# A change to a kernel

A Trainium2 kernel in Tile for eight cores. Each change is traced through the code before it is run; then its result is given, and at the end why.

## The inputs

From the reference program:

~~~python
kernel_name = 'mk_hybrid_d1_jaxref_r8_0c0990'
~~~

The reference program's inputs, by name, type and shape, before any split over the cores:

~~~text
L0_attn_a_x: bfloat16 [32, 256, 128]
L0_attn_a_Wq: bfloat16 [128, 128]
L0_attn_a_bq: bfloat16 [128]
L0_attn_a_Wk: bfloat16 [128, 16]
L0_attn_a_bk: bfloat16 [16]
L0_attn_a_Wv: bfloat16 [128, 16]
L0_attn_a_bv: bfloat16 [16]
L0_attn_a_Wo: bfloat16 [128, 128]
L0_attn_a_bo: bfloat16 [128]
L0_attn_b_Wqkv: bfloat16 [384, 128]
L0_attn_b_Wproj: bfloat16 [128, 128]
L0_attn_b_bproj: bfloat16 [128]
L0_ffn_W_exp: bfloat16 [128, 512]
L0_ffn_b_exp: bfloat16 [512]
L0_ffn_up_weights: bfloat16 [9, 256, 2, 2]
L0_ffn_up_bias: bfloat16 [512]
L0_ffn_down_weights: bfloat16 [9, 256, 2, 2]
L0_ffn_W_con: bfloat16 [512, 128]
L0_ffn_b_con: bfloat16 [128]
L0_ffn_down_bias: bfloat16 [128]
~~~

## The kernel

This version passes the check below.

~~~python
import numpy as np
import ml_dtypes
import concourse.bass as bass
from contextlib import ExitStack
from concourse import mybir
from concourse.libnrt import PhysicalAddress, get_dma_mask_from_physical, logical_to_physical_core_id
BF = mybir.dt.bfloat16
F32 = mybir.dt.float32
ACT = mybir.ActivationFunctionType
ALU = mybir.AluOpType
AX = mybir.AxisListType
NB = 4
T = 256
NTOK = NB * T
NEG = -1.0e30
SHIFT = 24.0
OK_LO, OK_HI = 1.0e-30, 1.0e30
LN_EPS = 1e-5
ATT_EPS = 1e-6
def input_shard_spec():
    return {"L0_attn_a_x": (("core_a", "core_b", "hbm"), None, None)}
def _consts():
    p = np.arange(128)
    cols = {}
    cols["I"] = np.eye(128)
    cols["C"] = np.eye(128) - 1.0 / 128
    cols["I4"] = (p[:, None] % 32 == p[None, :] % 32).astype(np.float64)
    ta = p % 32
    ua = np.arange(64)
    ok = (ua[None, :] >= ta[:, None]) & (ua[None, :] < ta[:, None] + 32)
    ma = np.where(ok, -SHIFT / 4, NEG)
    cols["MA"] = np.concatenate([ma, ma], axis=1)
    bm = (p[:, None] // 8 == p[None, :] // 8).astype(np.float64)
    cols["BM"] = np.concatenate([bm, bm], axis=1)
    perm = np.zeros((128, 128))
    for r in range(4):
        for j in range(4):
            for d in range(8):
                perm[(4 * r + j) * 8 + d, j * 32 + r * 8 + d] = 1.0
    cols["PERM"] = perm
    val = np.ones((128, 4))
    val[0:16, 0] = 0.0
    val[112:128, 3] = 0.0
    cols["VAL"] = val
    cols["OD"] = np.full((128, 1), 1.0 / 128)
    cols["AV"] = np.full((128, 128), 1.0 / 128)
    offs, arrs, o = {}, [], 0
    for k, a in cols.items():
        offs[k] = (o, a.shape[1])
        o += a.shape[1]
        arrs.append(a)
    return offs, np.concatenate(arrs, axis=1).astype(ml_dtypes.bfloat16)
def _rep():
    r = np.zeros((64, 7, 2, 128))
    for st in range(7):
        s = 1 << st
        for q in range(128):
            r[q % s, st, (q >> st) & 1, q] = 1.0
    return r.astype(ml_dtypes.bfloat16)
def mk(ap, dims, off=0):
    return bass.AP(ap.tensor, ap.offset + off, [list(ap.ap[0])] + [list(d) for d in dims])
def kernel(tc, ins, outs):
    nc = tc.nc
    g = lambda n: ins["L0_" + n][(slice(None),) * len(ins["L0_" + n].shape)]
    x_in = g("attn_a_x")
    out = outs[0][:, :, :]
    V, S, P, PE, SP = nc.vector, nc.scalar, nc.gpsimd, nc.tensor, nc.sync
    pid = nc.partition_id()
    offs, carr = _consts()
    ctab = nc.inline_tensor(carr, name="ctab")
    zer = nc.inline_tensor(np.zeros((1, 3584), ml_dtypes.bfloat16), name="zer")
    def run(gens):
        live = [[ge, d] for ge, d in gens]
        while live:
            for it in list(live):
                if it[1] > 0:
                    it[1] -= 1
                    continue
                try:
                    next(it[0])
                except StopIteration:
                    live.remove(it)
    def two(ge):
        for i, _ in enumerate(ge):
            if i % 2:
                yield
    with ExitStack() as es:
        cp = es.enter_context(tc.sbuf_pool(name="cp", bufs=1))
        wk = es.enter_context(tc.sbuf_pool(name="wk", bufs=4))
        psA = es.enter_context(tc.psum_pool(name="psA", bufs=4))
        psB = es.enter_context(tc.psum_pool(name="psB", bufs=4))
        def bank():
            return psB.tile([128, 512], F32, name="bank")
        def bankb():
            return psB.tile([128, 1024], BF, name="bank")
        def sbank():
            return psA.tile([128, 512], F32, name="sbank")
        mm = PE.matmul
        bs = ExitStack()
        bs.enter_context(tc.block(schedule_with_timeline_sim=True))
        xt = cp.tile([128, NB, 2, 128], BF, name="xt")
        xf = x_in.rearrange("b (p t) d -> p b t d", t=2)
        cst = cp.tile([128, carr.shape[1]], BF, name="cst")
        wq = cp.tile([128, 128], BF, name="wq")
        wkv = cp.tile([128, 32], BF, name="wkv")
        wo = cp.tile([128, 128], BF, name="wo")
        wqkv = cp.tile([128, 3, 128], BF, name="wqkv")
        wpr = cp.tile([128, 128], BF, name="wpr")
        wex = cp.tile([128, 512], BF, name="wex")
        wcn = cp.tile([128, 4, 128], BF, name="wcn")
        rowq = cp.tile([1, 4, 128], BF, name="rowq")
        rowk = cp.tile([1, 128], BF, name="rowk")
        rowo = cp.tile([1, 128], BF, name="rowo")
        rowp = cp.tile([1, 128], BF, name="rowp")
        row2 = cp.tile([2, 128], BF, name="row2")
        rowf = cp.tile([8, 128], BF, name="rowf")
        bvb = cp.tile([128, 16], BF, name="bvb")
        ones = cp.tile([2, 512], BF, name="ones")
        mhalf = cp.tile([128, 2], F32, name="mhalf")
        P.memset(mhalf[:], -0.5)
        S.preload_act_table_set("natural_log_exp_and_others")
        V.memset(rowq[:], 0.0)
        V.memset(rowk[:], 0.0)
        V.memset(ones[:], 1.0)
        one_row = ones[0:1, :]
        onesf = cp.tile([128, 512], BF, name="onesf")
        V.memset(onesf[:], 1.0)
        def warm(n):
            w = bank()
            for _ in range(n):
                mm(w[:], lhsT=onesf[:, 0:128], rhs=onesf[:], start=True, stop=True)
        warm(14)
        SP.dma_start(out=xt[:, 0], in_=xf[:, 0])
        S.dma_start(out=wq[:], in_=g("attn_a_Wq")[:, :])
        SP.dma_start(out=cst[:], in_=ctab[:])
        S.dma_start(out=wkv[:, 0:16], in_=g("attn_a_Wk")[:, :])
        SP.dma_start(out=xt[:, 1:4], in_=xf[:, 1:4])
        S.dma_start(out=wkv[:, 16:32], in_=g("attn_a_Wv")[:, :])
        bq = g("attn_a_bq")
        SP.dma_start(out=rowq[:].rearrange("o j (r s) -> o j r s", r=4)[:, :, :, 0:8],
                     in_=bq[:].rearrange("(r j d) -> j r d", r=4, j=4).unsqueeze(0))
        bk = g("attn_a_bk")
        for e in range(2):
            SP.dma_start(out=rowk[:].rearrange("o (g e s) -> o g e s", g=2, e=2)[:, :, e, 0:8],
                         in_=bk[:].rearrange("(g d) -> g d", g=2).unsqueeze(0))
        SP.dma_start(out=bvb[:], in_=g("attn_a_bv")[:].unsqueeze(0).to_broadcast([128, 16]))
        SP.dma_start(out=wo[:], in_=g("attn_a_Wo")[:, :])
        SP.dma_start(out=rowo[:], in_=g("attn_a_bo")[:].unsqueeze(0))
        def cn(name, rows=slice(0, 128)):
            o, n = offs[name]
            return cst[rows, o:o + n]
        I, C, I4, MA, BM, PERM, VAL, OD, AV = (cn(k) for k in
            ("I", "C", "I4", "MA", "BM", "PERM", "VAL", "OD", "AV"))
        rep = cp.tile([64, 7, 2, 128], BF, name="rep")
        SP.dma_start(out=rep[:], in_=nc.inline_tensor(_rep(), name="reptab")[:, :, :, :])
        tabs = {}
        for nm in ("up", "down"):
            w = g("ffn_%s_weights" % nm)
            for st in range(6, -1, -1):
                nb, s = 256 >> st, 1 << st
                t = cp.tile([s, nb, 4], BF, name="tab_%s%d" % (nm, st))
                SP.dma_start(out=t[:], in_=w[st].rearrange("(n s) i j -> s n (i j)", s=s))
                tabs[nm, st] = t
            v7 = cp.tile([128, 2, 4], BF, name="v7_" + nm)
            v8 = cp.tile([128, 2, 4], BF, name="v8_" + nm)
            SP.dma_start(out=v7[:], in_=w[7].rearrange("(n s) i j -> s n (i j)", s=128))
            SP.dma_start(out=v8[:], in_=w[8].rearrange("(n s) i j -> s n (i j)", s=128))
            tabs[nm, 7], tabs[nm, 8] = v7, v8
            if nm == "up":
                SP.dma_start(out=wex[:], in_=g("ffn_W_exp")[:, :])
        SP.dma_start(out=wcn[:], in_=g("ffn_W_con")[:, :].rearrange("(c p) d -> p c d", p=128))
        SP.dma_start(out=rowf[0:4, :], in_=g("ffn_b_exp")[:].rearrange("(c p) -> c p", p=128))
        SP.dma_start(out=rowf[4:8, :], in_=g("ffn_up_bias")[:].rearrange("(c p) -> c p", p=128))
        SP.dma_start(out=row2[0:1, :], in_=g("ffn_b_con")[:].unsqueeze(0))
        SP.dma_start(out=row2[1:2, :], in_=g("ffn_down_bias")[:].unsqueeze(0))
        SP.dma_start(out=rowp[:], in_=g("attn_b_bproj")[:].unsqueeze(0))
        SP.dma_start(out=wqkv[:], in_=g("attn_b_Wqkv")[:, :].rearrange("(k e) c -> e k c", e=128))
        SP.dma_start(out=wpr[:], in_=g("attn_b_Wproj")[:, :])
        xnt = cp.tile([128, NB, 2, 128], BF, name="xnt")
        mv = cp.tile([128, NB, 2, 2], F32, name="mv")
        rs1 = cp.tile([128, NB, 2], F32, name="rs1")
        def ln1(b):
            for t in range(2):
                st = wk.tile([128, 6], F32, name="bst")
                V.bn_stats(out=st[:], in_=xt[:, b, t, :])
                V.bn_aggr(out=mv[:, b, t, :], in_=st[:])
            V.tensor_scalar(out=rs1[:, b, :], in0=mv[:, b, :, 1], scalar1=LN_EPS, scalar2=None, op0=ALU.add)
            P.tensor_tensor(out=rs1[:, b, :], in0=rs1[:, b, :], in1=mhalf[:], op=ALU.pow)
        def ln1n(b):
            for t in range(2):
                V.tensor_scalar(out=xnt[:, b, t, :], in0=xt[:, b, t, :], scalar1=mv[:, b, t, 0:1],
                                scalar2=rs1[:, b, t:t + 1], op0=ALU.subtract, op1=ALU.mult)
        wqp = cp.tile([128, 4, 128], BF, name="wqp")
        wkp = cp.tile([128, 128], BF, name="wkp")
        Kp = [cp.tile([128, T + 32], BF, name="Kp%d" % b) for b in range(NB)]
        XN = [cp.tile([128, T + 32], BF, name="XN%d" % b) for b in range(NB)]
        V2 = [cp.tile([128, 4, 2, 18], BF, name="V2_%d" % b) for b in range(NB)]
        V.memset(wqp[:], 0.0)
        V.memset(wkp[:], 0.0)
        ln1(0)
        def presets(b):
            P.memset(mk(XN[b][:], [[T + 16, 2], [1, 16]]), 0.0)
            P.memset(mk(Kp[b][:], [[T + 16, 2], [1, 16]]), 0.0)
            P.memset(V2[b][:], 0.0)
            P.memset(mk(V2[b][0:64], [[18, 8]], 8), 1.0)
            P.memset(mk(V2[b][64:128], [[18, 8]], 17), 1.0)
        presets(0)
        V.tensor_copy(out=mk(wqp[:, 0, :], [[128, 4], [32, 4], [1, 8]]),
                      in_=mk(wq[:], [[8, 4], [32, 4], [1, 8]]))
        V.tensor_copy(out=mk(wkp[:], [[64, 2], [32, 2], [1, 8]]),
                      in_=mk(wkv[:], [[8, 2], [0, 2], [1, 8]]))
        ln1n(0)
        for b in range(1, NB):
            ln1(b)
            presets(b)
        bcolA = cp.tile([128, 8], F32, name="bcolA")
        bvm = cp.tile([128, 4, 16], BF, name="bvm")
        wop = cp.tile([128, 128], BF, name="wop")
        m1 = cp.tile([128, 1], F32, name="m1")
        P.memset(m1[:], -1.0)
        epsc = cp.tile([128, 1], F32, name="epsc")
        P.memset(epsc[:], ATT_EPS)
        epsl = cp.tile([128, 1], F32, name="epsl")
        P.memset(epsl[:], LN_EPS)
        mhalf4 = cp.tile([128, 4], F32, name="mhalf4")
        P.memset(mhalf4[:], -0.5)
        def setup_a():
            pb = bank()
            for k in range(4):
                mm(pb[:, k:k + 1], lhsT=rowq[:, k, :], rhs=one_row[:, 0:1], start=True, stop=True)
            mm(pb[:, 4:5], lhsT=rowk[:], rhs=one_row[:, 0:1], start=True, stop=True)
            mm(pb[:, 5:6], lhsT=rowo[:], rhs=one_row[:, 0:1], start=True, stop=True)
            V.tensor_copy(out=bcolA[:, 0:6], in_=pb[:, 0:6])
            V.tensor_tensor(out=bvm[:], in0=mk(bvb[:], [[0, 4], [1, 16]]), in1=mk(VAL, [[1, 4], [0, 16]]), op=ALU.mult)
        def setup_o():
            pb = bank()
            mm(pb[:, 0:128], lhsT=PERM, rhs=wo[:], start=True, stop=True)
            S.copy(out=wop[:], in_=pb[:, 0:128])
        def layernorm(xTb, xn_out, dve):
            p1 = bank()
            mm(p1[:, 0:T], lhsT=C, rhs=xTb, start=True, stop=True)
            sq = wk.tile([128, T], BF, name="sq")
            if dve:
                xc = wk.tile([128, T], BF, name="xc")
                V.tensor_copy(out=xc[:], in_=p1[:, 0:T])
                V.tensor_tensor(out=sq[:], in0=xc[:], in1=xc[:], op=ALU.mult)
            else:
                S.activation(out=sq[:], in_=p1[:, 0:T], func=ACT.Square)
            yield
            for t in range(2):
                mm(p1[:, T + t:T + t + 1], lhsT=sq[:, t * 128:(t + 1) * 128], rhs=OD, start=True, stop=True)
            vv = wk.tile([128, 2], F32, name="vv")
            V.tensor_scalar(out=vv[:], in0=p1[:, T:T + 2], scalar1=LN_EPS, scalar2=None, op0=ALU.add)
            rs = wk.tile([128, 2], BF, name="rs")
            P.tensor_tensor(out=rs[:], in0=vv[:], in1=mhalf[:], op=ALU.pow)
            yield
            yield
            p3 = bank()
            for t in range(2):
                mm(p3[:, t * 128:(t + 1) * 128], lhsT=mk(rs[:, t:t + 1], [[0, 128]]), rhs=I, start=True, stop=True)
            V.tensor_tensor(out=xn_out, in0=xTb, in1=p3[:, 0:T], op=ALU.mult)
            yield
        def keep_warm(n):
            if n:
                w = sbank()
                for _ in range(n):
                    mm(w[:, 0:T], lhsT=onesf[:, 0:128], rhs=onesf[:, 0:T], start=True, stop=True)
        def lnpair(xp, xn_out, on_act):
            p1 = bank()
            mm(p1[:], lhsT=C, rhs=xp, start=True, stop=True)
            if not on_act:
                keep_warm(6)
            sq = wk.tile([128, 512], BF, name="sq2")
            S.activation(out=sq[:], in_=p1[:], func=ACT.Square)
            yield
            p2 = bank()
            for t in range(4):
                mm(p2[:, t:t + 1], lhsT=sq[:, t * 128:(t + 1) * 128], rhs=OD, start=True, stop=True)
            rs = wk.tile([128, 4], BF, name="rs4")
            vv = wk.tile([128, 4], F32, name="vv4")
            if on_act:
                S.activation(out=vv[:], in_=p2[:, 0:4], func=ACT.Ln, bias=epsl[:])
                S.activation(out=rs[:], in_=vv[:], func=ACT.Exp, scale=-0.5)
            else:
                V.tensor_scalar(out=vv[:], in0=p2[:, 0:4], scalar1=LN_EPS, scalar2=None, op0=ALU.add)
                P.tensor_tensor(out=rs[:], in0=vv[:], in1=mhalf4[:], op=ALU.pow)
            yield
            if not on_act:
                keep_warm(6)
            p3 = bank()
            for h in range(2):
                for t in (2 * h, 2 * h + 1):
                    mm(p3[:, t * 128:(t + 1) * 128], lhsT=mk(rs[:, t:t + 1], [[0, 128]]), rhs=I, start=True, stop=True)
                V.tensor_tensor(out=xn_out[:, h * T:(h + 1) * T], in0=xp[:, h * T:(h + 1) * T], in1=p3[:, h * T:(h + 1) * T],
                                op=ALU.mult)
            yield
        def four(name):
            t = cp.tile([128, NB, T], BF, name=name)
            return t, [t[:, b, :] for b in range(NB)]
        (_, x1), (x2a, x2), (x3a, x3) = four("x1"), four("x2"), four("x3")
        (xn1, xn1b), (xn2, xn2b), (xn3, xn3b) = four("xn1"), four("xn2"), four("xn3")
        yo = cp.tile([128, NB, 2, 128], BF, name="yo")
        rall = cp.tile([128, NB, 32], F32, name="rall")
        mine = cp.tile([1, 1], F32, name="mine")
        fall = cp.tile([1, 8, 1], F32, name="fall")
        flag = cp.tile([1, 1], mybir.dt.int32, name="flag")
        def check():
            rf = rall[:].rearrange("p b n -> p (b n)")
            cl = cp.tile([128, NB * 32], F32, name="cl")
            V.tensor_scalar(out=cl[:], in0=rf, scalar1=OK_LO, scalar2=OK_HI, op0=ALU.max, op1=ALU.min)
            eq = cp.tile([128, NB * 32], BF, name="eq")
            V.tensor_tensor(out=eq[:], in0=cl[:], in1=rf, op=ALU.is_equal)
            pc = bank()
            mm(pc[0:1, 0:NB * 32], lhsT=onesf[:, 0:1], rhs=eq[:], start=True, stop=True)
            ct = cp.tile([1, 1], F32, name="ct")
            V.tensor_reduce(out=ct[:], in_=pc[0:1, 0:NB * 32], axis=AX.X, op=ALU.min)
            V.tensor_scalar(out=mine[:], in0=ct[:], scalar1=127.5, scalar2=None, op0=ALU.is_lt)
        def attn_a(b, slow=False):
            if b and not slow:
                ln1n(b)
            pb = bank()
            for t in range(2):
                mm(mk(pb[:], [[2, 128]], t), lhsT=xnt[:, b, t, :], rhs=I, start=True, stop=True)
            xn = XN[b][:, 16:16 + T]
            S.copy(out=xn, in_=pb[:, 0:T])
            if b == 0 and not slow:
                setup_a()
            yield
            Q = wk.tile([128, 1024], BF, name="Q")
            for h in range(2):
                pq = bank()
                for j in range(2):
                    mm(pq[:, j * T:(j + 1) * T], lhsT=wqp[:, 2 * h + j, :], rhs=xn, start=True, stop=True)
                if h == 0:
                    V.tensor_tensor(out=mk(Q[:], [[32, 2], [128, 8], [1, 32]], 64 * h),
                                    in0=mk(pq[:], [[T, 2], [32, 8], [1, 32]]),
                                    in1=mk(bcolA[:, 2 * h:2 * h + 1], [[1, 2], [0, 8], [0, 32]]), op=ALU.add)
                else:
                    for j in range(2):
                        S.activation(out=mk(Q[:], [[128, 8], [1, 32]], 64 * h + 32 * j),
                                     in_=mk(pq[:], [[32, 8], [1, 32]], j * T), func=ACT.Identity,
                                     bias=bcolA[:, 2 * h + j:2 * h + j + 1])
            pk = bank()
            mm(pk[:, 0:T], lhsT=wkp[:], rhs=xn, start=True, stop=True)
            S.activation(out=Kp[b][:, 16:16 + T], in_=pk[:, 0:T], func=ACT.Identity, bias=bcolA[:, 4:5])
            yield
            pv = bank()
            for n in range(8):
                m, e = n // 2, n % 2
                mm(pv[64 * e:64 * e + 64, m * 16:m * 16 + 16], lhsT=XN[b][:, 32 * n:32 * n + 64],
                   rhs=wkv[:, 16:32], start=True, stop=True)
            for e in range(2):
                r_ = slice(64 * e, 64 * e + 64)
                V.tensor_tensor(out=mk(V2[b][r_], [[36, 4], [18, 2], [1, 8]], 9 * e),
                                in0=pv[r_, 0:64].rearrange("p (m g d) -> p m g d", m=4, g=2),
                                in1=bvm[r_].rearrange("p m (g d) -> p m g d", g=2), op=ALU.add)
            if b == 0 and not slow:
                setup_o()
            mx = wk.tile([128, 4, 8], BF, name="mx") if slow else None
            rr = [slice(32 * r, 32 * r + 32) for r in range(4)]
            for h in range(2 if slow else 0):
                yield
                R2 = (2 * h, 2 * h + 1)
                pa = {r: sbank() for r in R2}
                for r in R2:
                    mm(pa[r][:], lhsT=I4, rhs=mk(MA, [[0, 8], [1, 64]]), start=True, stop=True)
                for n in range(8):
                    for r in R2:
                        mm(pa[r][:, n * 64:(n + 1) * 64], lhsT=Q[rr[r], 128 * n:128 * n + 128],
                           rhs=Kp[b][rr[r], 32 * n:32 * n + 64], start=False, stop=True, skip_group_check=True)
                for r in R2:
                    V.tensor_reduce(out=mx[:, r, :], in_=pa[r][:].rearrange("p (n u) -> p n u", n=8),
                                    axis=AX.X, op=ALU.max, negate=True)
            PT = wk.tile([128, 4, 512], BF, name="PT")
            for h in range(2):
                yield
                R2 = (2 * h, 2 * h + 1)
                ps = {r: sbank() for r in R2}
                for r in R2:
                    mm(ps[r][:], lhsT=MA, rhs=mk(I4, [[0, 4], [1, 128]]), start=True, stop=True)
                for n in range(8):
                    m, e = n // 2, n % 2
                    for r in R2:
                        mm(ps[r][64 * e:64 * e + 64, m * 128:(m + 1) * 128], lhsT=Kp[b][rr[r], 32 * n:32 * n + 64],
                           rhs=Q[rr[r], 128 * n:128 * n + 128], start=False, stop=True, skip_group_check=True)
                for r in R2:
                    for n in range(8 if slow else 0):
                        m, e = n // 2, n % 2
                        mm(ps[r][64 * e:64 * e + 64, m * 128:(m + 1) * 128], lhsT=mk(mx[:, r, n:n + 1], [[0, 64]]),
                           rhs=I, start=False, stop=True, skip_group_check=True)
                    ex = S.activation(out=PT[:, r, :], in_=ps[r][:], func=ACT.Exp)
            A["exp"].append(ex.ins)
            yield
            po = (sbank if b >= 3 else bank)()
            for r in range(4):
                for m in range(4):
                    mm(mk(po[:], [[36, 2], [1, 9]], m * 72 + r * 9), lhsT=PT[:, r, m * 128:(m + 1) * 128],
                       rhs=V2[b][:, m, r // 2, :], start=True, stop=True)
            ri = rall[:, b, :]
            V.reciprocal(out=ri, in_=mk(po[:], [[9, 32]], 8))
            on = wk.tile([128, 32, 8], BF, name="on")
            V.tensor_tensor(out=on[:], in0=mk(po[:], [[9, 32], [1, 8]]), in1=mk(ri, [[1, 32], [0, 8]]), op=ALU.mult)
            oT = wk.tile([128, T], BF, name="oT")
            V.transpose(out=oT[:], in_=on[:].rearrange("p n d -> p (n d)"))
            yield
            py = (sbank if b >= 3 else bank)()
            mm(py[:, 0:T], lhsT=wop[:], rhs=oT[:], start=True, stop=True)
            for t in range(2):
                mm(mk(py[:], [[2, 128]], t), lhsT=xt[:, b, t, :], rhs=I, start=False, stop=True, skip_group_check=True)
            late = b == 3
            if late:
                V.tensor_scalar(out=x1[b], in0=py[:, 0:T], scalar1=bcolA[:, 5:6], scalar2=None, op0=ALU.add)
            else:
                S.activation(out=x1[b], in_=py[:, 0:T], func=ACT.Identity, bias=bcolA[:, 5:6])
            yield
            yield from layernorm(x1[b], xn1b[b], late)
        W = {}
        A = {k: [] for k in ("exp", "gelu", "tab", "rd", "gelu2")}
        def prep():
            Gm, Vc = {}, {}
            for nm in ("up", "down"):
                vc = cp.tile([128, 2, 2, 2, 2], BF, name="Vc_" + nm)
                for c1o in range(2):
                    P.tensor_tensor(out=vc[:, c1o], in0=mk(tabs[nm, 8][:], [[4, 2], [1, 2], [0, 2]], 2 * c1o),
                                    in1=mk(tabs[nm, 7][:], [[2, 2], [4, 2], [1, 2]]), op=ALU.mult)
                Vc[nm] = vc
            for nm in ("up", "down"):
                f0, f1 = bank(), bank()
                o = 0
                F = {}
                for st in range(6, -1, -1):
                    nb, s = 256 >> st, 1 << st
                    dst = f0[:] if st == 0 else f1[:, o:o + 2 * nb]
                    for i in range(2):
                        mm(dst, lhsT=rep[0:s, st, i, :], rhs=tabs[nm, st][:, :, 2 * i:2 * i + 2],
                           start=(i == 0), stop=(i == 1))
                    F[st] = dst
                    if st:
                        o += 2 * nb
                gp = wk.tile([128, 8], BF, name="gst6")
                V.tensor_copy(out=gp[:], in_=F[6])
                for st in range(5, -1, -1):
                    n = 256 >> st
                    gn = cp.tile([128, 512], BF, name="G_" + nm) if st == 0 else wk.tile([128, 2 * n], BF, name="gst%d" % st)
                    V.tensor_tensor(out=gn[:].rearrange("p (n j) -> p n j", j=2), in0=F[st].rearrange("p (n j) -> p n j", j=2),
                                    in1=mk(gp[:], [[1, n], [0, 2]]), op=ALU.mult)
                    gp = gn
                Gm[nm] = gp
                yield
            for b in range(NB):
                P.memset(vext[b][:, :, 128:256], 1.0)
            Du = cp.tile([128, 4, 4, 128], BF, name="Du")
            Wd = cp.tile([128, 4, 4, 128], BF, name="Wd")
            for c in range(4):
                P.tensor_tensor(out=Du[:, c], in0=mk(I, [[0, 4], [1, 128]]),
                                in1=mk(Vc["up"][:], [[4, 4], [0, 128]], c), op=ALU.mult)
                yield
            for c in range(4):
                P.tensor_tensor(out=Wd[:, c], in0=mk(wcn[:, c, :], [[0, 4], [1, 128]]),
                                in1=mk(Vc["down"][:], [[1, 4], [0, 128]], 4 * c), op=ALU.mult)
                yield
            bcolB = cp.tile([128, 8], F32, name="bcolB")
            pb = bankb()
            PE.transpose(pb[:, 0:8], rowf[:], I[0:8, 0:8])
            V.tensor_copy(out=bcolB[:], in_=pb[:, 0:8])
            bex = cp.tile([128, 4], BF, name="bex")
            V.tensor_copy(out=bex[:], in_=pb[:, 0:4])
            wexT = cp.tile([128, 4, 128], BF, name="wexT")
            pb = bank()
            for c in range(4):
                mm(pb[:, c * 128:(c + 1) * 128], lhsT=wex[:, c * 128:(c + 1) * 128], rhs=C, start=True, stop=True)
            S.copy(out=wexT[:].rearrange("p c d -> p (c d)"), in_=pb[:, 0:512])
            yield
            muT = cp.tile([128, 4, 128], BF, name="muT")
            pb = bankb()
            for c in range(4):
                PE.transpose(pb[:, c * 128:(c + 1) * 128], Gm["up"][:, c * 128:(c + 1) * 128], I)
            S.copy(out=muT[:].rearrange("p c d -> p (c d)"), in_=pb[:, 0:512])
            yield
            R = cp.tile([128, 4, 128], BF, name="R")
            pb, pb2 = bank(), bank()
            for c in range(4):
                mm(pb[:, c * 128:(c + 1) * 128], lhsT=muT[:, c, :], rhs=wexT[:, c, :], start=True, stop=True)
                mm(pb2[:, c:c + 1], lhsT=muT[:, c, :], rhs=bex[:, c:c + 1], start=True, stop=True)
            S.copy(out=R[:].rearrange("p c d -> p (c d)"), in_=pb[:])
            rb = cp.tile([128, 4], F32, name="rb")
            V.tensor_copy(out=rb[:], in_=pb2[:, 0:4])
            yield
            b1 = cp.tile([128, 4], F32, name="b1")
            b1t = cp.tile([128, 4, 4], F32, name="b1t")
            V.tensor_tensor(out=b1t[:], in0=Vc["up"][:].rearrange("p a b c d -> p (a b) (c d)"),
                            in1=mk(rb[:], [[0, 4], [1, 4]]), op=ALU.mult)
            V.tensor_reduce(out=b1[:], in_=b1t[:], axis=AX.X, op=ALU.add)
            V.tensor_tensor(out=b1[:], in0=b1[:], in1=bcolB[:, 4:8], op=ALU.add)
            W1 = cp.tile([128, 512], BF, name="W1")
            pb = bank()
            for c in range(4):
                mm(pb[:], lhsT=R[:, c, :], rhs=Du[:, c].rearrange("p a b -> p (a b)"), start=(c == 0), stop=(c == 3))
            S.copy(out=W1[:], in_=pb[:])
            yield
            colB = cp.tile([128, 2], F32, name="colB")
            ybb = cp.tile([128, 128], F32, name="ybb")
            pb = bank()
            mm(pb[:, 0:1], lhsT=row2[:], rhs=ones[:, 0:1], start=True, stop=True)
            mm(pb[:, 1:2], lhsT=rowp[:], rhs=one_row[:, 0:1], start=True, stop=True)
            mm(pb[:, 128:256], lhsT=ones[:, 0:128], rhs=row2[:], start=True, stop=True)
            V.tensor_copy(out=colB[:], in_=pb[:, 0:2])
            V.tensor_copy(out=ybb[:], in_=pb[:, 128:256])
            yield
            W2 = cp.tile([128, 4, 128], BF, name="W2")
            pb = bank()
            for c in range(4):
                for co in range(4):
                    mm(pb[:, c * 128:(c + 1) * 128], lhsT=Gm["down"][:, c * 128:(c + 1) * 128], rhs=Wd[:, co, c, :],
                       start=(co == 0), stop=(co == 3))
            S.copy(out=W2[:].rearrange("p c d -> p (c d)"), in_=pb[:])
            yield
            wqkvU = cp.tile([128, 3, 128], BF, name="wqkvU")
            wqkvT = cp.tile([128, 3, 128], BF, name="wqkvT")
            wprT = cp.tile([128, 128], BF, name="wprT")
            pb = bankb()
            for k in range(3):
                PE.transpose(pb[:, k * 128:(k + 1) * 128], wqkv[:, k, :], I)
            PE.transpose(pb[:, 384:512], wpr[:], I)
            S.copy(out=wqkvU[:].rearrange("p c d -> p (c d)"), in_=pb[:, 0:384])
            S.copy(out=wprT[:], in_=pb[:, 384:512])
            yield
            pb = bank()
            mm(pb[:, 0:384], lhsT=C, rhs=wqkvU[:].rearrange("p c d -> p (c d)"), start=True, stop=True)
            S.copy(out=wqkvT[:].rearrange("p c d -> p (c d)"), in_=pb[:, 0:384])
            V.tensor_copy(out=every[:, :, 0, 0:1], in_=wqkvT[:, 0:1, 0:NB].rearrange("p a b -> p b a"))
            for h in range(2):
                SP.dma_start(out=every[:, 2 * h:2 * h + 2].rearrange("p b r f -> p (b r f)"),
                             in_=zer[0:1, :].to_broadcast([128, 3584]))
            W.update(W1=W1, W2=W2, b1=b1, wqkvT=wqkvT, wprT=wprT, ycol=colB[:, 0:1], pcol=colB[:, 1:2], ybb=ybb)
        vext = [cp.tile([128, 2, 256], BF, name="vext%d" % b) for b in range(NB)]
        every = cp.tile([128, NB, 7, 256], BF, name="every")
        def after(key):
            st = ExitStack()
            here = nc.cur_bb.bb.instructions
            for i in A[key]:
                if any(i is k for k in here):
                    st.enter_context(tc.issue_after(i))
            return st
        def ffn_h(xn, key, mine):
            n = xn.shape[-1]
            G = wk.tile([128, 4, 2 * T], BF, name="Gf")
            for c in range(4):
                ph = sbank()
                mm(ph[:, 0:n], lhsT=W["W1"][:, c * 128:(c + 1) * 128], rhs=xn, start=True, stop=True)
                with after(key):
                    ge = S.activation(out=G[:, c, 0:n], in_=ph[:, 0:n], func=ACT.Gelu, bias=W["b1"][:, c:c + 1])
            A[mine].append(ge.ins)
            return G
        def pair(t, q):
            return t[:, 2 * q:2 * q + 2, :].rearrange("p b t -> p (b t)")
        def ffn1(q):
            G = ffn_h(pair(xn1, q), "exp", "gelu")
            yield
            for j in range(2):
                b = 2 * q + j
                py = bank()
                o = py[:, 0:T]
                for c in range(4):
                    mm(o, lhsT=W["W2"][:, c, :], rhs=G[:, c, j * T:(j + 1) * T], start=(c == 0), stop=(c == 3))
                V.scalar_tensor_tensor(out=x2[b], in0=o, scalar=W["ycol"], in1=x1[b], op0=ALU.add, op1=ALU.add)
            yield
            yield from lnpair(pair(x2a, q), pair(xn2, q), True)
        def attn_b(b):
            xn = xn2b[b]
            pq, pv = bank(), bank()
            mm(pq[:], lhsT=AV, rhs=onesf[:], start=True, stop=True)
            mm(pq[:, 0:T], lhsT=W["wqkvT"][:, 0, :], rhs=xn, start=False, stop=True, skip_group_check=True)
            for t in range(2):
                mm(pq[:, T + t * 128:T + (t + 1) * 128], lhsT=xn[:, t * 128:(t + 1) * 128], rhs=W["wqkvT"][:, 1, :],
                   start=False, stop=True, skip_group_check=True)
                mm(pv[:, t * 128:(t + 1) * 128], lhsT=xn[:, t * 128:(t + 1) * 128], rhs=W["wqkvT"][:, 2, :],
                   start=True, stop=True)
            ee = wk.tile([128, 512], BF, name="ee")
            with after("tab"):
                S.activation(out=ee[:], in_=pq[:], func=ACT.Exp, bias=m1[:])
            ph = wk.tile([128, 512], BF, name="phi")
            V.scalar_tensor_tensor(out=ph[:], in0=ee[:], scalar=1.0, in1=pq[:], op0=ALU.min, op1=ALU.max)
            S.copy(out=vext[b][:, :, 0:128], in_=pv[:, 0:T].rearrange("p (t e) -> p t e", t=2))
            yield
            pkv = bank()
            for t in range(2):
                mm(pkv[:, 0:256], lhsT=ph[:, T + t * 128:T + (t + 1) * 128], rhs=vext[b][:, t, :],
                   start=(t == 0), stop=(t == 1))
            kv = wk.tile([128, 256], BF, name="kv")
            V.tensor_tensor(out=kv[:], in0=pkv[:, 0:256], in1=BM, op=ALU.mult)
            yield
            pn = sbank()
            mm(pn[:, T:2 * T], lhsT=kv[:, 128:256], rhs=ph[:, 0:T], start=True, stop=True)
            mm(pn[:, 0:T], lhsT=kv[:, 0:128], rhs=ph[:, 0:T], start=True, stop=True)
            ld = wk.tile([128, T], F32, name="ld")
            S.activation(out=ld[:], in_=pn[:, T:2 * T], func=ACT.Ln, bias=epsc[:])
            rd = wk.tile([128, T], F32, name="rd")
            A["rd"].append(S.activation(out=rd[:], in_=ld[:], func=ACT.Exp, scale=-1.0).ins)
            ob = wk.tile([128, T], BF, name="ob")
            V.tensor_tensor(out=ob[:], in0=pn[:, 0:T], in1=rd[:], op=ALU.mult)
            yield
            py = bank()
            mm(py[:, 0:T], lhsT=W["wprT"][:], rhs=ob[:], start=True, stop=True)
            V.scalar_tensor_tensor(out=x3[b], in0=py[:, 0:T], scalar=W["pcol"], in1=x2[b], op0=ALU.add, op1=ALU.add)
            yield
        def attn_bp(q):
            for _ in zip(attn_b(2 * q), attn_b(2 * q + 1)):
                yield
            yield from lnpair(pair(x3a, q), pair(xn3, q), False)
        def ffn2(bs):
            G = ffn_h(xn3[:, bs[0]:bs[-1] + 1, :].rearrange("p b t -> p (b t)"), "rd", "gelu2")
            yield
            for j, b in enumerate(bs):
                py = bank()
                for t in range(2):
                    mm(py[:, t * 128:(t + 1) * 128], lhsT=mk(x3[b], [[2, 128]], t), rhs=I, start=(t == 0),
                       stop=True, skip_group_check=(t > 0))
                for c in range(4):
                    for t in range(2):
                        mm(py[:, t * 128:(t + 1) * 128], lhsT=mk(G[:, c, :], [[2, 128]], j * T + t),
                           rhs=W["W2"][:, c, :], start=False, stop=True, skip_group_check=True)
                V.tensor_tensor(out=yo[:, b], in0=py[:, 0:T].rearrange("p (t d) -> p t d", t=2),
                                in1=mk(W["ybb"][:], [[0, 2], [1, 128]]), op=ALU.add)
        group = [list(range(8))]
        of = out.rearrange("(r b) (p t) d -> p b r (t d)", r=8, t=2)
        def finish(flags):
            with tc.collective(replica_groups=group, shared_outs=[every[:], fall[:]], sems=NB + flags) as cc:
                if flags:
                    inc = cc.remote_dma_broadcast_einops(fall[:], mine[:], remote_sem=cc.sems[NB], repeat="R p f -> S p R f")
                    cc.wait_inc(cc.sems[NB], inc, acquire=[fall[:]])
                for arm in tc.SwitchCoreId([mybir.EngineType.Pool], n=128):
                    rank = arm.logical % 8
                    base = arm.logical - rank
                    phys = [logical_to_physical_core_id(base + r, arm.node_id_4) for r in range(8)]
                    masks = [get_dma_mask_from_physical(phys[r], phys[0]) for r in range(8)]
                    pa = PhysicalAddress.from_phys(phys[0], node_id=arm.node_id_4)
                    if not rank:
                        cc.wait_entry_barrier(synchronizes=[every[:]])
                    for b in range(NB):
                        if rank:
                            cc.remote_dma(every[:, b, rank - 1, :], yo[:, b].rearrange("p t d -> p (t d)"),
                                          remote_sem=cc.sems[b], pid=pa.pnc, routing_id=pa.rid, dma_engine_mask=masks[rank])
                        else:
                            cc.wait_inc(cc.sems[b], sum(bin(m).count("1") for m in masks[1:]), acquire=[every[:, b]])
            with tc.If(pid == 0):
                for b in range(NB):
                    SP.dma_start(out=of[:, b, 0], in_=yo[:, b].rearrange("p t d -> p (t d)"))
                for b in range(NB):
                    (SP if b % 2 else S).dma_start(out=of[:, b, 1:8], in_=every[:, b])
        run([(attn_a(0), 0), (attn_a(1), 1), (two(prep()), 3), (attn_a(2), 4), (attn_a(3), 6)])
        check()
        run([(ffn1(q), 0) for q in range(2)])
        with after("gelu"):
            A["tab"].append(S.preload_act_table_set("natural_log_exp_and_others").ins)
        run([(attn_bp(q), 0) for q in range(2)])
        run([(ffn2(u), k * 0) for k, u in enumerate(((0,), (1,), (2, 3)))])
        bs.close()
        finish(1)
        V.tensor_reduce(out=flag[:], in_=fall[:].rearrange("p r f -> p (r f)"), axis=AX.X, op=ALU.max)
        bad = nc.values_load(flag[0:1, 0:1], min_val=0, max_val=1)
        with tc.If(bad != 0):
            run([(attn_a(b, True), 0) for b in range(NB)])
            run([(ffn1(q), 0) for q in range(2)])
            S.preload_act_table_set("natural_log_exp_and_others")
            run([(attn_bp(q), 0) for q in range(2)])
            run([(ffn2(u), k * 0) for k, u in enumerate(((0,), (1,), (2, 3)))])
            finish(0)
~~~

## The check

Each version is built for the chip and then run in the instruction-level simulator with its race detector on. The run must end, and the outputs must be finite and agree with the reference within bounds. A version can fail by a data race, a semaphore race, a deadlock, NaN or inf, wrong values, a read of memory that it has not written, or a refusal by the build. The simulator fills memory that was never written with NaN and refuses most reads of bytes that still belong to an earlier tile. Tile gives a tile its slot at its first write; tiles of one tag take their slots in the order in which the code first writes them, while other ready work may be reordered; a deadlock over slots is found when the kernel is built.

## Change 1, to the kernel above

~~~diff
--- before.py
+++ after.py
@@ -13,8 +13,8 @@
 T = 256
 NTOK = NB * T
 NEG = -1.0e30
-SHIFT = 24.0
-OK_LO, OK_HI = 1.0e-30, 1.0e30
+SHIFT = 40.0
+OK_LO, OK_HI = 1.0e-35, 1.0e30
 LN_EPS = 1e-5
 ATT_EPS = 1e-6
 def input_shard_spec():
~~~

### Trace

1. The diff has one hunk with two lines. `SHIFT` goes from 24.0 to 40.0 and feeds `ma = np.where(ok, -SHIFT / 4, NEG)`, so it changes values in the `MA` columns of `cst`. `OK_LO` goes from 1e-30 to 1e-35, while `OK_HI` stays at 1e30; both are immediates of the clamp in `check()`. No tile, tag, bank, semaphore, shape or index changes.

2. `MA` value. The table entry becomes -40/4 = -10, against -6 before. `_consts` casts to `ml_dtypes.bfloat16`; -10 = -1.25·2^3 is exact. `carr` keeps its width, so `offs` is unchanged and `ctab` has the same bytes.

3. How the entry reaches the scores. `mm(ps[r][:], lhsT=MA, rhs=mk(I4, [[0, 4], [1, 128]]), start=True, ...)` gives, at key row u and column q, the sum over p of MA[p,u]·I4[p,q]. I4 is one for the four p with p%32 == q%32, and `ma` depends only on p%32, so the sum is 4·(-10) = -40 for allowed keys and about -4e30 for masked ones. The score matmuls use `start=False` on the same bank, after the full-bank write, and TensorE writes land in issue order. The exponent is then s-40. Near 40, fp32 spacing is about 4e-6, negligible beside bf16 `PT`.

4. Does the shift cancel? `po` takes `PT` against `V2`, whose column 8 or 17 is 1.0 for every key, pads included. `V.reciprocal(out=ri, ...)` inverts that sum and `on` multiplies by it. Numerator and denominator both carry e^-40; no epsilon is added in between. `ATT_EPS` enters only `attn_b` through `epsc`. The ratio is unchanged.

5. Is there underflow on typical rows? e^-40 is about 4.2e-18. With s = 0 on 32 keys the sum is 1.4e-16 and `ri` is 7.4e15, inside [1e-35, 1e30]. bf16 has the fp32 exponent range, so `PT` at 4e-18 is normal with full relative precision. Edge windows: n = 0 has 16 pad keys with K zeroed by `presets`, hence s = 0, so the sum is at least 6.8e-17.

6. Low side of the range. `ri` ≤ 1e30 needs sum ≥ 1e-30, so log-sum-exp of s ≥ -69.1+40 = -29.1, where it was -45.1. Could a row between those bounds give wrong output? It would make `eq` zero, `ct` below 127.5 and `mine` 1, and the flag sends all cores to the slow path. An accepted row has sum ≥ 1e-30; a term lost near 1e-38 is 1e-8 of it, so accepted rows stay accurate. A row whose 32 allowed keys all score below about -29 after layer norm would need large weights; the draw itself is not printed.

7. High side. `ri` ≥ 1e-35 permits sum up to 1e35, log-sum-exp ≤ 80.6+40 = 120.6, formerly 93.1. Is the wider bound safe? The fp32 limit is 3.4e38, so numerators have a factor of 3400 for V values; 1e-35 lies above the smallest normal, 1.18e-38, so the reciprocal and the immediate are normal numbers. Overflowed sums give `ri` = 0, which the clamp raises to 1e-35, so `is_equal` is false and the row is still flagged. Overflow now begins at s near 128 rather than 112, so Inf becomes less likely.

8. Slow path. `pa` uses `lhsT=I4, rhs=mk(MA, ...)`, again -40 for allowed keys. `mx` holds -(max(s)-40) in bf16. Then `ps` is s-40 plus `mx`, about s-max(s). Rounding of `mx` is the same factor for the row's numerator and denominator. A max of 0 gives `mx` = 40, exact. This path is valid under the new shift, and its tiles and waits are unaltered.

9. Check constants. `V.tensor_scalar(... scalar1=OK_LO, scalar2=OK_HI, op0=ALU.max, op1=ALU.min)` runs on fp32 `rf` into fp32 `cl`; a value inside the range passes unaltered, so equality holds. Instruction and operands remain legal. The count of 128 rows against 127.5 is unchanged.

10. Weighing. Dependencies, slots and semaphores are identical, so B, C, D, G and H have no source in this diff. The riskiest effect is a smaller low-side margin, closed by `OK_HI` through `check()` and by the max-subtracting path. The widened low limit stays in normal fp32. The forecast is a pass; the residual risk is an unprinted input draw that drives rows into the slow path.

Verdict before the run: it passes the check (chance of passing: 95 in 100).

### Result

The version passed the check.

## Why change 1 passed

A near version produced NaN or inf:

~~~text
concourse.bass_interp.WorkerFailure: Worker process crashed during simulation: 1 (exit code 1), 2 (exit code 1), 3 (exit code 1), 4 (exit code 1), 5 (exit code 1), 6 (exit code 1), 7 (exit code 1), 8 (exit code 1)
Worker 1 raised bass_rust.NonfiniteError: rall_306 has 32768 nonfinite elements, 100%
(The other workers' errors are in this exception's `raised`, and on stderr.)
~~~

From that version to this one:

~~~diff
--- before.py
+++ after.py
@@ -14,6 +14,6 @@
 NTOK = NB * T
 NEG = -1.0e30
-SHIFT = 192.0
-OK_LO, OK_HI = 1.0e-30, 1.0e30
+SHIFT = 40.0
+OK_LO, OK_HI = 1.0e-35, 1.0e30
 LN_EPS = 1e-5
 ATT_EPS = 1e-6
~~~

Softmax is unchanged by a constant shift only while the shifted exponentials stay representable. `MA` holds -40/4 = -10, exact in bf16, and the matmul with `I4` sums four copies, so `func=ACT.Exp` sees s - 40. With s = 0, each term is about 4.2e-18 and a 32-key sum about 1.4e-16. `V.reciprocal(out=ri, ...)` then gives about 7.4e15, inside `OK_LO, OK_HI`, and the multiplication by `ri` cancels the shift.

The near version has `SHIFT = 192.0`. e^-192 is about 4e-84, far below the smallest fp32 subnormal (about 1.4e-45), so terms vanish in fp32 unless s is about 89 or more, and in the bf16 tile `PT`, whose subnormals end near 9.2e-41, unless s is about 99 or more. The denominators become 0 and their reciprocals infinite: the message names `rall_306` as 100% nonfinite. Its 32768 is not the tile's element count, 128·4·32 = 16384; the message does not explain that.

`check()` would flag Inf, because the clamp returns `OK_HI`, but the run stopped on the nonfinite value, so the max-subtracting path gave no rescue. The protecting line is therefore `SHIFT = 40.0`. The `OK_LO` part of the edit does not prevent the infinity. The deciding rule is fp32 range, read from the code and borne out by the message.

On a chip. No chip run of this version is shown, and a pass in the simulator leaves that open.

The trace in hindsight. Step 5's floor for the edge windows is false: by `ua[None, :] >= ta[:, None]`, query ta of block n = 0 admits only 16 - ta pad keys, and none from ta = 16 on, so 6.8e-17 is a floor at ta = 0 alone. Step 2's "the same bytes" holds for the size of `ctab` only, since its `MA` entries go from -6 to -10. Neither slip changes the forecast. Step 4 and the typical case of step 5 decided it: the shift cancels, and typical denominators stay normal at about 1.4e-16 with reciprocals near 7.4e15. The bounds in steps 6 and 7 recount correctly: -29.1 against -45.1, and 120.6 against 93.1.

Step 6 left the drawn inputs open, since they are not printed; "would need large weights" was a guess. The pass settles that these inputs produce no failing row, but not whether the slow path was taken. Step 7's handling of overflowed sums by `check()` was not run; the near version shows that the simulator can stop on a nonfinite value in `rall` without the fallback rescuing the run.

To carry over. When the constant shift of a softmax changes, work out the exponentials, their sum and its reciprocal in fp32 for ordinary scores. A later range check does not help in a simulator run that stops at the first infinity.
